# A change to a kernel

A Trainium2 kernel in raw Bass. Each change is traced through the code before it is run; then its result is given, and at the end why.

## The inputs

From the reference program:

~~~python
kernel_name = 'mk_rec_standalone_d1_rec_r8_a6d737'
_drawn_inputs = setup_inputs
def setup_inputs(seed: int=0):
    np.random.seed(seed)
    _w = jnp.asarray
    def _rec_inputs():
        import jax
        import jax.numpy as jnp
        _rk = jax.random.key(seed)
        r_x = -0.000112629 + 1.00026 * jax.random.normal(jax.random.fold_in(_rk, 1), (1024, 50, 300), jnp.float32)
        r_label_embedding = -1.64977e-06 + 0.999867 * jax.random.normal(jax.random.fold_in(_rk, 2), (1024, 200, 300), jnp.float32)
        return (r_x, r_label_embedding)
    r_x, r_label_embedding = _rec_inputs()
    def _L0_rec_setup():
        import jax, jax.numpy as jnp
        import numpy as np
        E, U, C, T, N, B, K = (300, 300, 4, 8, 50, 512, 200)
        P = E * (E - 1) // 2
        PAD = jnp.float32(-2 ** 32 + 1)
        def _attn_pool(x, mask, w_a, b_a, w_b):
            score = jnp.exp((x @ w_a + b_a) @ w_b)
            score = jnp.where(mask == 0, PAD, score)
            p = jax.nn.softmax(score, axis=1)
            return jnp.einsum('bne,bn->be', x, p[..., 0])
        key = jax.random.key(seed)
        ks = jax.random.split(key, 20)
        s = 0.02
        return {'x': jax.random.normal(ks[0], (B, N, E), jnp.float32), 'label_embedding': jax.random.normal(ks[1], (B, K, U), jnp.float32), 'w1': jax.random.normal(ks[2], (E, T), jnp.float32) * s, 'b1': jnp.zeros((T,), jnp.float32), 'w2': jax.random.normal(ks[3], (T, 1), jnp.float32) * s, 'w3': jax.random.normal(ks[4], (E, T), jnp.float32) * s, 'b3': jnp.zeros((T,), jnp.float32), 'w4': jax.random.normal(ks[5], (T, 1), jnp.float32) * s, 'w5': jax.random.normal(ks[6], (2 * E, E), jnp.float32) * s, 'b5': jnp.zeros((E,), jnp.float32), 'w6': jax.random.normal(ks[7], (E, E), jnp.float32) * s, 'b6': jnp.zeros((E,), jnp.float32), 'w7': jax.random.normal(ks[8], (P, E), jnp.float32) * s, 'b7': jnp.zeros((E,), jnp.float32), 'w8': jax.random.normal(ks[9], (2 * E, U), jnp.float32) * s, 'b8': jnp.zeros((U,), jnp.float32), 'v': jax.random.uniform(ks[10], (E, C), jnp.float32)}
    _L0_rec_all = _L0_rec_setup()
    _L0_rec_in = {k: v for k, v in _L0_rec_all.items() if k in ('w1', 'b1', 'w2', 'w3', 'b3', 'w4', 'w5', 'b5', 'w6', 'b6', 'w7', 'b7', 'w8', 'b8', 'v')}
    del _L0_rec_all
    return {'r_x': r_x, 'r_label_embedding': r_label_embedding, 'L0_rec_w1': _L0_rec_in['w1'], 'L0_rec_b1': _L0_rec_in['b1'], 'L0_rec_w2': _L0_rec_in['w2'], 'L0_rec_w3': _L0_rec_in['w3'], 'L0_rec_b3': _L0_rec_in['b3'], 'L0_rec_w4': _L0_rec_in['w4'], 'L0_rec_w5': _L0_rec_in['w5'], 'L0_rec_b5': _L0_rec_in['b5'], 'L0_rec_w6': _L0_rec_in['w6'], 'L0_rec_b6': _L0_rec_in['b6'], 'L0_rec_w7': _L0_rec_in['w7'], 'L0_rec_b7': _L0_rec_in['b7'], 'L0_rec_w8': _L0_rec_in['w8'], 'L0_rec_b8': _L0_rec_in['b8'], 'L0_rec_v': _L0_rec_in['v']}
def setup_inputs(seed=0):
    import zlib
    import numpy as np
    out = dict(_drawn_inputs(seed))
    spreads = {'L0_rec_b1': (0.0, 0.8),
     'L0_rec_b3': (0.0, 0.8),
     'L0_rec_b5': (0.0, 0.1),
     'L0_rec_b6': (0.0, 0.1),
     'L0_rec_b7': (0.0, 0.1),
     'L0_rec_b8': (0.0, 0.1)}
    factors = {'L0_rec_w1': 8.0, 'L0_rec_w2': 8.0, 'L0_rec_w3': 8.0, 'L0_rec_w4': 8.0}
    for name, (base, spread) in spreads.items():
        noise = np.random.default_rng([zlib.crc32(name.encode()), seed]).standard_normal(out[name].shape)
        drawn = base * np.exp(spread * noise) if base else spread * noise
        out[name] = jnp.asarray(drawn.astype(out[name].dtype))
    for name, factor in factors.items():
        out[name] = (out[name] * factor).astype(out[name].dtype)
    return out
~~~

## The kernel

This version passes the check below. Parts that the changes do not touch are left out, as marked.

~~~python
from contextlib import ExitStack
import concourse.bass as bass
import numpy as np
from concourse import mybir
F32 = mybir.dt.float32
U32 = mybir.dt.uint32
BF16 = mybir.dt.bfloat16
ALU = mybir.AluOpType
ACT = mybir.ActivationFunctionType
AX = mybir.AxisListType
P = 128
E = 300
PAD = float(-2 ** 32 + 1)
REST = E - 2 * P
FOLD = 8
QUAD = 4
CUSTOM = (4, 4, 1)
NA, NB, ND = 8, 8, 3
LEFTS = ("A32", "A64", "B32", "B64", "B96", "C")
def unit_table():
    units, buf = [], 0
    for k in range(NA):
# ... lines 23 to 52 left out
    units, _ = unit_table()
# ... lines 54 to 78 left out
LAST_ROWS = 50
UNITS, BUFS = unit_table()
NU = len(UNITS)
OWN = NA + NB + ND
LAST_USE = [max(k for k, u in enumerate(UNITS) if u[1] == b or u[0] == "own" and u[1] == b - 1) for b in range(BUFS)]
NT = sum(u[3] for u in UNITS)
UNIT_TILE = [sum(u[3] for u in UNITS[:k]) for k in range(NU + 1)]
def rec_kernel(nc, x, label, w13, w24, w5, w6, w8, bcols, b8, w7p, vleft, vright, out):
    B, N, _ = x.shape
    K = label.shape[1]
    HID = w24.shape[0]
    VC = vleft.shape[1] // NT
    CHUNKS = [(c * P, min(P, E - c * P)) for c in range((E + P - 1) // P)]
    NCH = len(CHUNKS)
    NBT = B // P
    GB = 2
    G = NBT // GB
    L = GB * P
    NS = 2 * NBT
    GS = 2 * GB
    UB = P // FOLD
    M = 2 * UB
    PARTS = P // 2 // UB
    T = N // FOLD
    TT = PARTS * T
    CUTS = [(0, T)] if T <= 7 else [(0, 7), (7, T)]
    CHUNK = [(j, t0, t1) for j in range(PARTS) for t0, t1 in CUTS]
    XT = max(t1 - t0 for _, t0, t1 in CHUNK)
    XCH = len(CHUNK)
    XROWS = 2 * TT
    XSLOTS = 9
    HALVES = [GS] + [NS - GS] + [0] * (G - 1)
    FIRST = [sum(HALVES[:k]) for k in range(len(HALVES))]
    ROUNDS = [1 << k for k in range(FOLD.bit_length() - 1)]
    LR = 5
    LC = K // LR
    LSLOTS = 13
    SSLOTS = 2
    CSLOTS = 4
    WSLOTS = 3
    WUNITS = 2
    NWB = (NU + WUNITS - 1) // WUNITS
    AHEAD = 2
    WCOLS = WUNITS * QUAD * E
    HEAD_ROWS = 8
    X_UNTIL = 75
    LABEL_FROM = 11
    ctx = ExitStack()
    with ctx:
        def sb(name, shape, dt=F32):
            return ctx.enter_context(nc.sbuf_tensor(name, shape, dt))
        def sem(name):
            return ctx.enter_context(nc.semaphore(name))
        stream = sb("stream", [P, max(XSLOTS * XT, LSLOTS * LR) * E])
        xring = stream[:, 0:XSLOTS * XT * E].rearrange("p (k t e) -> p k t e", k=XSLOTS, t=XT)
        lring = stream[:, 0:LSLOTS * LR * E].rearrange("p (k r e) -> p k r e", k=LSLOTS, r=LR)
        wring = sb("wring", [P, WSLOTS, WCOLS])
        sring = sb("sring", [P, SSLOTS, QUAD * L])
        cring = sb("cring", [P, CSLOTS, QUAD * L])
        hT = sb("hT", [P, G, NCH, L])
        lefts = sb("lefts", [P, len(LEFTS), L])
        f6T = sb("f6T", [P, NCH, L])
        poolT = sb("poolT", [P, 2, NCH, 2, P // 2])
        flat = sb("flat", [P, 2, E])
        flat7 = sb("flat7", [P, GB, E])
        f7T = sb("f7T", [P, GB, NCH, P])
        wts = sb("wts", [P, TT, 2, UB])
        out8 = sb("out8", [P, 2 * GB, E])
        score = sb("score", [P, GB, K])
        w5sb = sb("w5sb", [P, 2 * NCH, E])
        w6sb = sb("w6sb", [P, NCH, E])
        w8sb = sb("w8sb", [P, 2 * NCH, E])
        ubc = sb("ubc", [P, 2, E + 1])
        onehot = sb("onehot", [P, UB])
        both = sb("both", [P, 2, UB])
        headmask = sb("headmask", [P, 2])
        den = sb("den", [P, 2, 2])
        denjunk = sb("denjunk", [P, 2])
        ident = sb("ident", [P, P])
        ones = sb("ones", [1, P])
        brow = sb("brow", [1, E])
        bcol = sb("bcol", [P, 3, NCH])
        gcol = sb("gcol", [P, NT])
        small = sb("small", [P, 3, 2, 3 * TT + 3 * PARTS])
        junk = sb("junk", [P, 2, 2, E], BF16)
        absjunk = sb("absjunk", [P, 2, E], BF16)
        absum = sb("absum", [P, 3, TT])
        masked = sb("masked", [P, 3, TT])
        padv = sb("padv", [P, 1])
        tick = sb("tick", [P, 1])
        w1T = cring[0:HID, 0, 0:2 * E + 2].rearrange("p (k e) -> p k e", k=2)
        w2sb = sb("w2sb", [HID, 2])
        w2bc = sb("w2bc", [HID, 2, P])
        scratch = wring[:].rearrange("p s c -> p (s c)")
        vl, vr, vp = (scratch[:, k * NT * VC:(k + 1) * NT * VC] for k in range(3))
        A_ROWS, B_ROWS = P + 64, P + 96
        C_ROWS, D_ROWS = P + REST - 1, P + 11
        hrows = [nc.dram_tensor(f"hrows{k}", [A_ROWS + B_ROWS + C_ROWS + D_ROWS, L], F32, kind="Internal").ap()
                 for k in range(G)]
        A0, B0, C0 = 0, A_ROWS, A_ROWS + B_ROWS
        D0 = C0 + C_ROWS
        STORES = 2 + -(-C_ROWS // REST) + -(-D_ROWS // 12)
        LEFT_LOADS = 9
        bank = [ctx.enter_context(nc.psum_tensor(f"bank{k}", [P, 512], F32)) for k in range(8)]
        acc, pooled, side = bank[0:4], bank[4:6], bank[6:8]
        setup_in = sem("setup_in")
        v_in = sem("v_in")
        w_in = sem("w_in")
# ... lines 187 to 206 left out
        side_mm = sem("side_mm")
        side_ev = sem("side_ev")
        h_ready = sem("h_ready")
        a_stored = [sem(f"a_stored{g}") for g in range(G)]
# ... lines 211 to 229 left out
        TAIL_STEPS = GB * LC
        ROWS = [(c, t, hd) for c, (_, t0, t1) in enumerate(CHUNK) for t in range(t0, t1) for hd in range(2)]
        def x_rows_by(ph, u):
            if ph == -1:
                return min((u + 1) * HEAD_ROWS, HALVES[0] * XROWS)
            if ph == G:
                return 0
            return HALVES[ph + 1] * XROWS * min(u + 1, X_UNTIL) // X_UNTIL
        def labels_by(ph, u):
            if ph < 1 or u < 0:
                return 0
            if ph == G:
                return min((u + 1) * LR, GB * K)
            return GB * K * max(0, u + 1 - LABEL_FROM) // (NU - LABEL_FROM)
        def x_end(ph, s):
            u = 0
            while x_rows_by(ph, u) < (s + 1) * XROWS:
                u += 1
            return u
        def after_half(ph, u, head, late):
            if ph == G:
                return []
            back = head if ph == -1 else late
            return [FIRST[ph + 1] + s for s in range(HALVES[ph + 1]) if x_end(ph, s) + back == u]
        def last_step(ph):
            return {-1: x_end(-1, GS - 1) + 8, G: TAIL_STEPS}.get(ph, NU)
        EXP, SOFT, MAX, WEIGH = (0, 0), (1, 1), (1, 1), (2, 2)
        POOL, DEN, POOL_OUT = (2, 3), (6, 8), (6, 8)
        TURN, TURN_OUT = (6, 9), (6, 11)
        MIX, MIX_OUT = (6, 12), (6, 14)
        X_LOAD = (3, 4)
        F7_OUT, F7_TURN, F7_TURNED, OUT8, OUT8_OUT = 1, 2, 3, 4, 5
        F6, F6_OUT, OUT8_START = 10, 11, NU - 3
        block = ctx.enter_context(nc.Block())
        @block.sync
        def _(sp):
            def rows_in(dst, src, s):
                full = E // P
                sp.dma_start(dst[:, 0:full, :], src[0:full * P, :].rearrange("(c p) n -> p c n", p=P)).then_inc(s, 16)
                sp.dma_start(dst[0:E - full * P, full, :], src[full * P:E, :]).then_inc(s, 16)
            def x_load(n):
                j, t0, t1 = CHUNK[n % XCH]
                sp.dma_start(xring[:, n % XSLOTS, 0:t1 - t0, :],
                             x_v[n // XCH * PARTS + j, :, t0:t1, :]).then_inc(x_in[n % XSLOTS], 16)
            def l_load(n):
                sp.dma_start(lring[:, n % LSLOTS], label_v[n // LC, :, n % LC]).then_inc(l_in[n % LSLOTS], 16)
            def turned(g, row, pitch, rows, tiles):
                return bass.AP(hrows[g].tensor, row * L, [[L, rows], [pitch * L, tiles], [1, L]])
            def left_load(g):
                sp.wait_ge(h_stored[g], 16 * STORES)
                for k, name in enumerate(LEFTS):
                    dst, s = lefts[:, k, :], left_in
                    if name == "C":
                        for q in range(4):
                            sp.dma_start(dst[32 * q:32 * q + 32], hrows[g][C0:C0 + 32]).then_inc(s, 16)
                    else:
                        row = (A0 if name[0] == "A" else B0) + int(name[1:])
                        sp.dma_start(dst, hrows[g][row:row + P]).then_inc(s, 16)
            def s_load(n):
                g, buf = n // BUFS, n % BUFS
                slot, s = sring[:, n % SSLOTS], s_in[n % SSLOTS]
                if buf == 0:
                    sp.wait_ge(a_stored[g], 16 * 2)
                if buf < OWN:
                    row = (A0 + QUAD * buf if buf < NA else B0 + QUAD * (buf - NA) if buf < NA + NB
                           else D0 + QUAD * (buf - NA - NB))
                    src = bass.AP(hrows[g].tensor, row * L, [[L, P], [1, QUAD * L]])
                    sp.dma_start(slot, src).then_inc(s, 16)
                    if buf == 0:
                        left_load(g)
# ... lines 300 to 302 left out
                if own < 2:
                    j0 = 1 - own
                    if own == 0:
                        half = 0 if left else 64
                        sp.dma_start(tiles[0:64, 0, :], hrows[g][A0 + half:A0 + half + 64]).then_inc(s, 16)
                        sp.dma_start(tiles[64:P, 0, :], hrows[g][B0 + half:B0 + half + 64]).then_inc(s, 16)
                    i0, ni = (0, 3) if own == 0 else (3, 4)
                    for k, (r0, r1) in enumerate(((0, REST), (REST, 2 * REST), (2 * REST, P))):
                        src = turned(g, C0, 0, r1 - r0, ni) if left else turned(g, C0 + 3 * i0 + 1 + k, 3, r1 - r0, ni)
                        sp.dma_start(tiles[r0:r1, j0:j0 + ni, :], src).then_inc(s, 16)
                else:
                    for r in range(4):
                        pitch = 0 if left else 3 * L
                        row = C0 + 40 + r + (0 if left else 3)
                        src = bass.AP(hrows[g].tensor, row * L, [[pitch, 7], [1, L]])
                        sp.dma_start(tiles[7 * r:7 * r + 7, 0, :], src).then_inc(s, 16)
                    row = C0 + (0 if left else 22)
                    sp.dma_start(tiles[28:LAST_ROWS, 0, :], hrows[g][row:row + 22]).then_inc(s, 16)
            sp.dma_start(w1T, w13.rearrange("h (k e) -> h k e", k=2)).then_inc(setup_in, 16)
            sp.dma_start(w2sb[:], w24).then_inc(setup_in, 16)
            for n in range(XSLOTS):
                x_load(n)
            rows_in(w5sb[:, 0:NCH], w5[0:E, :], w_in)
            rows_in(w5sb[:, NCH:2 * NCH], w5[E:2 * E, :], w_in)
            rows_in(w6sb, w6, w_in)
            rows_in(w8sb[:, 0:NCH], w8[0:E, :], w_in)
            rows_in(w8sb[:, NCH:2 * NCH], w8[E:2 * E, :], w_in)
            sp.dma_start(brow[:], b8.rearrange("(o e) -> o e", o=1)).then_inc(w_in, 16)
            sp.dma_start(bcol[:].rearrange("p k c -> p (k c)"), bcols).then_inc(w_in, 16)
            for ph in range(-1, G + 1):
                if ph == 0:
                    for n in range(SSLOTS):
                        s_load(n)
                if ph == 1:
                    sp.wait_ge(x_used, NS)
                    for n in range(LSLOTS):
                        l_load(n)
                for u in range(last_step(ph)):
                    if 0 <= ph < G:
                        for b in [b for b in range(BUFS) if LAST_USE[b] == u]:
                            n = ph * BUFS + b + SSLOTS
                            if n < G * BUFS:
                                sp.wait_ge(c_ready, ph * NU + u + 1)
                                s_load(n)
                    l0 = max(0, ph - 1) * GB * LC
                    for n in range(l0 + labels_by(ph, u - 1) // LR, l0 + labels_by(ph, u) // LR):
                        if n + LSLOTS < NBT * LC:
                            sp.wait_ge(l_used, n + 1)
                            l_load(n + LSLOTS)
                    for s in after_half(ph, u, *X_LOAD):
                        sp.wait_ge(x_used, s + 1)
                        for c in range(XCH):
                            n = s * XCH + c
# ... lines 356 to 358 left out
        def _(pool):
            ki = [0]
            def step(ins):
                ki[0] += 1
                ins.then_inc(consts, 1)
                pool.wait_ge(consts, ki[0])
            step(nc.gpsimd.memset(ident[:], 0.0))
            step(nc.gpsimd.affine_select(out=ident[:], in_=ident[:], compare_op=ALU.not_equal, fill=1.0,
                                         base=0, pattern=[[-1, P]], channel_multiplier=1))
            def rows_out(g):
                pool.wait_ge(h_ready, GS * (g + 1))
                h, dst = hT[:, g], hrows[g]
                pool.dma_start(dst[B0:B0 + P], h[:, 1, :]).then_inc(h_stored[g], 16)
                pool.dma_start(dst[B0 + P:B0 + B_ROWS], h[0:B_ROWS - P, 1, :]).then_inc(h_stored[g], 16)
                for r in range(0, C_ROWS, REST):
                    n = min(REST, C_ROWS - r)
                    pool.dma_start(dst[C0 + r:C0 + r + n], h[0:n, 2, :]).then_inc(h_stored[g], 16)
                for r in range(0, D_ROWS, 12):
                    n = min(12, D_ROWS - r)
                    pool.dma_start(dst[D0 + r:D0 + r + n], h[32:32 + n, 2, :]).then_inc(h_stored[g], 16)
            def scores_out(m):
                pool.wait_ge(l_used, (m + 1) * LC)
                pool.dma_start(out_v[m], score[:, m % GB, :]).then_inc(out_stored[m % GB], 16)
            for g in range(G):
                rows_out(g)
            for m in range(NBT):
                scores_out(m)
            for b in range(GB):
                pool.wait_ge(out_stored[b], 16 * G)
        @block.tensor
        def _(pe):
            ops = [0]
            def side_bank():
                ops[0] += 1
                if ops[0] > 2:
                    pe.wait_ge(side_ev, ops[0] - 2)
                return side[(ops[0] - 1) % 2]
            def turn(src):
                dst = side_bank()
                for c, (o, n) in enumerate(CHUNKS):
                    mm = pe.transpose(dst[0:n, c * P:(c + 1) * P], src[:, o:o + n], ident[:])
                mm.then_inc(side_mm, 1)
            def pool_rows(s):
                if s >= 2:
                    pe.wait_ge(pool_out, s - 1)
                pe.wait_ge(wts_done, 2 * (s + 1))
                dst = pooled[s % 2]
                for t in range(T):
                    for j in range(PARTS):
                        c = next(c for c in range(XCH) if CHUNK[c][0] == j and CHUNK[c][1] <= t < CHUNK[c][2])
                        pe.matmul(dst[j * M:(j + 1) * M, 0:E], wts[:, j * T + t].rearrange("p h b -> p (h b)"),
                                  xring[:, (s * XCH + c) % XSLOTS, t - CHUNK[c][1], :], start=(t == 0), stop=(t == T - 1))
                for j in range(PARTS):
                    mm = pe.matmul(dst[j * M:(j + 1) * M, E:E + 2], both[:].rearrange("p h b -> p (h b)"),
                                   part[s % 3][:, :, j], start=True, stop=True)
                mm.then_inc(x_used, 1)
            def mix(s):
                pe.wait_ge(w_in, 16 * 12)
                dst = side_bank()
                pe.wait_ge(side_ev, ops[0] - 1)
                for c, (o, n) in enumerate(CHUNKS):
                    for q in range(2 * NCH):
                        nk = CHUNKS[q % NCH][1]
                        mm = pe.matmul(dst[0:n, c * P // 2:(c + 1) * P // 2], w5sb[0:nk, q, o:o + n],
                                       poolT[0:nk, s % 2, q % NCH, q // NCH, :],
                                       start=(q == 0), stop=(q == 2 * NCH - 1))
                mm.then_inc(side_mm, 1)
            def linear(g):
                pe.wait_ge(h_ready, GS * (g + 1))
                for o, n in CHUNKS:
                    dst = side_bank()
                    for c, (_, nk) in enumerate(CHUNKS):
                        mm = pe.matmul(dst[0:n, 0:L], w6sb[0:nk, c, o:o + n], hT[0:nk, g, c, :],
                                       start=(c == 0), stop=(c == NCH - 1))
                    mm.then_inc(side_mm, 1)
            def unit(g, u):
                _, _, j0, n = UNITS[u]
                k = g * NU + u
                if u == 0 and g >= 2:
                    pe.wait_ge(f7_out, (g - 1) * GB)
                pe.wait_ge(c_ready, k + 1)
                pe.wait_ge(w7_ready, k + 1)
                first = UNIT_TILE[u - u % WUNITS]
                for j in range(n):
                    t = UNIT_TILE[u] + j
                    rows = P if t < NT - 1 else LAST_ROWS
                    w = wring[0:rows, (g * NWB + u // WUNITS) % WSLOTS, (t - first) * E:(t - first + 1) * E]
                    for b in range(GB):
                        lhs = cring[0:rows, k % CSLOTS, (j0 + j) * L + b * P:(j0 + j) * L + (b + 1) * P]
                        mm = pe.matmul(acc[(g * GB + b) % 4][:, 0:E], lhs, w, start=(t == 0), stop=(t == NT - 1))
                mm.then_inc(c_used, 1)
            def out8_from_f6(m):
                dst, b = pooled[m % GB], m % GB
                pe.matmul(dst[:, 0:E], ones[:], brow[:], start=True, stop=False)
                for c, (_, n) in enumerate(CHUNKS):
                    pe.matmul(dst[:, 0:E], f6T[0:n, c, b * P:(b + 1) * P], w8sb[0:n, c, :], start=False, stop=False)
            def out8_from_f7(m):
                dst, b = pooled[m % GB], m % GB
                for c, (_, n) in enumerate(CHUNKS):
                    mm = pe.matmul(dst[:, 0:E], f7T[0:n, b, c, :], w8sb[0:n, NCH + c, :],
                                   start=False, stop=(c == NCH - 1))
                mm.then_inc(out8_mm, 1)
            pe.wait_ge(setup_in, 32)
            pe.wait_ge(vconsts, 3)
            for hd in range(2):
                pe.matmul(side[hd][:, 0:E + 1], w2bc[:, hd, :], w1T[:, hd, :],
                          start=True, stop=True).then_inc(set_mm, 1)
            pe.wait_ge(consts, 2)
            pe.wait_ge(u_ready, 2)
            pe.wait_ge(vconsts, 6)
            for ph in range(-1, G + 1):
                for u in range(last_step(ph)):
                    if 0 <= ph < G:
                        unit(ph, u)
                    for s in after_half(ph, u, *POOL):
                        pool_rows(s)
                    for s in after_half(ph, u, *TURN):
                        pe.wait_ge(pool_out, s + 1)
                        turn(flat[:, s % 2, :])
                    for s in after_half(ph, u, *MIX):
                        mix(s)
                    if ph >= 1 and u == F7_TURN:
                        for b in range(GB):
                            pe.wait_ge(f7_out, (ph - 1) * GB + b + 1)
                            turn(flat7[:, b, :])
                    if ph >= 1 and u == OUT8:
                        for b in range(GB):
                            pe.wait_ge(side_ev, ops[0] - (GB - 1 - b))
                            out8_from_f7((ph - 1) * GB + b)
                    if 0 <= ph < G and u == F6:
                        linear(ph)
                    if 0 <= ph < G and u == OUT8_START:
                        pe.wait_ge(pool_out, NS)
                        pe.wait_ge(side_ev, ops[0])
                        if ph >= 1:
                            pe.wait_ge(out8_ready, ph * GB)
                        for b in range(GB):
                            out8_from_f6(ph * GB + b)
        @block.scalar
        def _(act):
            ops = [0]
            def side_bank():
                ops[0] += 1
                act.wait_ge(side_mm, ops[0])
                return side[(ops[0] - 1) % 2]
            def cp(dst, src):
                return nc.scalar.activation(dst, src, ACT.Copy)
            def biased(dst, src, col):
                return nc.scalar.activation(dst, src, ACT.Identity, bias=col)
            def absolute(s, q):
                c, t, _ = ROWS[2 * q]
                n, k = s * XCH + c, s * TT + q
                at = CHUNK[c][0] * T + t
                if t == CHUNK[c][1]:
                    act.wait_ge(x_in[n % XSLOTS], 16 * (n // XSLOTS + 1))
                if k >= 2:
                    act.wait_ge(abs_done, k - 1)
                nc.scalar.activation(absjunk[:, k % 2, :], xring[:, n % XSLOTS, t - CHUNK[c][1], :], ACT.Abs,
                                     accum_out=absum[:, s % 3, at:at + 1]).then_inc(abs_done, 1)
            def exps(s):
                act.wait_ge(dots_done, TT * (s + 1))
                for hd in range(2):
                    ins = nc.scalar.activation(expo[s % 3][:, hd, :], dots[s % 3][:, hd, :], ACT.Exp,
                                               bias=ubc[:, hd, E:E + 1])
                ins.then_inc(exp_done, 1)
            def softexp(s):
                k = s % 3
                act.wait_ge(max_done, s + 1)
                nc.scalar.activation(prob[k], expo[k], ACT.Exp).then_inc(prob_raw, 1)
            def pools_out(s):
                act.wait_ge(den_done, 2 * (s + 1))
                nc.scalar.activation(flat[:, s % 2, :], pooled[s % 2][:, 0:E], ACT.Copy,
                                     scale=den[:, s % 2, 1:2]).then_inc(pool_out, 1)
            def pools_turned(s):
                src = side_bank()
                for c, (_, n) in enumerate(CHUNKS):
                    ins = cp(poolT[0:n, s % 2, c].rearrange("p h (j u) -> p h j u", u=UB),
                             src[0:n, c * P:(c + 1) * P].rearrange("p (j h u) -> p h j u", h=2, u=UB))
                ins.then_inc(side_ev, 1)
            def features_out(s):
                src, g, b = side_bank(), s // GS, s % GS * (P // 2)
                for c, (_, n) in enumerate(CHUNKS):
                    ins = biased(hT[0:n, g, c, b:b + P // 2], src[0:n, c * P // 2:(c + 1) * P // 2],
                                 bcol[0:n, 0, c:c + 1])
                ins.then_inc(side_ev, 1)
                act.wait_ge(side_ev, ops[0])
                act.sem_inc(h_ready, 1)
                if s % GS == GS - 1:
                    act.dma_start(hrows[g][A0:A0 + P], hT[:, g, 0, :]).then_inc(a_stored[g], 16)
                    act.dma_start(hrows[g][A0 + P:A0 + A_ROWS], hT[0:A_ROWS - P, g, 0, :]).then_inc(a_stored[g], 16)
            def linear_out():
                for c, (_, n) in enumerate(CHUNKS):
                    src = side_bank()
                    biased(f6T[0:n, c, :], src[0:n, 0:L], bcol[0:n, 1, c:c + 1]).then_inc(side_ev, 1)
            def f7_turned(b):
                src = side_bank()
                for c, (_, n) in enumerate(CHUNKS):
                    ins = biased(f7T[0:n, b, c, :], src[0:n, c * P:(c + 1) * P], bcol[0:n, 2, c:c + 1])
                ins.then_inc(side_ev, 1)
            def w7_load(n):
                g, k = n // NWB, n % NWB
                a, z = UNIT_TILE[k * WUNITS] * E, UNIT_TILE[min((k + 1) * WUNITS, NU)] * E
                if n >= WSLOTS:
                    before = n - WSLOTS
                    act.wait_ge(c_used, before // NWB * NU + min((before % NWB + 1) * WUNITS, NU))
                act.dma_start(wring[:, n % WSLOTS, 0:z - a], w7p[:, a:z]).then_inc(w7_in[n % WSLOTS], 16)
            def w7_scale(k):
                g, u = k // NU, k % NU
                n = g * NWB + u // WUNITS
                first = UNIT_TILE[u - u % WUNITS]
                if u % WUNITS == 0:
                    act.wait_ge(w7_in[n % WSLOTS], 16 * (n // WSLOTS + 1))
                for t in range(UNIT_TILE[u], UNIT_TILE[u + 1]):
                    w = wring[:, n % WSLOTS, (t - first) * E:(t - first + 1) * E]
                    ins = nc.scalar.activation(w, w, ACT.Copy, scale=gcol[:, t:t + 1])
                ins.then_inc(w7_ready, 1)
            act.dma_start(vl, vleft).then_inc(v_in, 16)
            act.dma_start(vr, vright).then_inc(v_in, 16)
            act.wait_ge(u_ready, 2)
            for ph in range(-1, G + 1):
                if ph == 0:
                    act.wait_ge(g_ready, 2)
                    for n in range(2):
                        w7_load(n)
                    for k in range(AHEAD):
                        w7_scale(k)
                for u in range(last_step(ph)):
# ... lines 586 to 592 left out
                    if 0 <= ph < G:
                        if u % WUNITS == 0 and ph * NWB + u // WUNITS + 2 < G * NWB:
                            w7_load(ph * NWB + u // WUNITS + 2)
                        if ph * NU + u + AHEAD < G * NU:
                            w7_scale(ph * NU + u + AHEAD)
                    for s in after_half(ph, u, *POOL_OUT):
                        pools_out(s)
                    for s in after_half(ph, u, *TURN_OUT):
                        pools_turned(s)
                    for s in after_half(ph, u, *MIX_OUT):
                        act.wait_ge(w_in, 16 * 12)
                        features_out(s)
                    if ph >= 1 and u == F7_OUT:
                        act.wait_ge(c_used, ph * NU)
                        for b in range(GB):
                            m = (ph - 1) * GB + b
                            cp(flat7[:, b, :], acc[m % 4][:, 0:E]).then_inc(f7_out, 1)
                    if ph >= 1 and u == F7_TURNED:
                        for b in range(GB):
                            f7_turned(b)
                    if ph >= 1 and u == OUT8_OUT:
                        for b in range(GB):
                            m = (ph - 1) * GB + b
                            act.wait_ge(out8_mm, m + 1)
                            if m >= 2 * GB:
                                act.wait_ge(l_used, (m - 2 * GB + 1) * LC)
                            cp(out8[:, m % (2 * GB), :], pooled[b][:, 0:E]).then_inc(out8_ready, 1)
                    if 0 <= ph < G and u == F6_OUT:
                        linear_out()
        @block.vector
        def _(dve):
            nc.vector.memset(ones[:], 1.0).then_inc(vconsts, 1)
            nc.vector.memset(padv[:], PAD).then_inc(vconsts, 1)
            dve.wait_ge(setup_in, 32)
            nc.vector.tensor_copy(w2bc[:], w2sb[:].unsqueeze(2).to_broadcast([HID, 2, P])).then_inc(vconsts, 1)
# ... lines 628 to 632 left out
            dve.wait_ge(g_ready, 1)
            nc.vector.tensor_reduce(gcol[:], vp.rearrange("p (t c) -> p t c", c=VC), AX.X, ALU.add).then_inc(g_ready, 1)
            dve.wait_ge(u_ready, 2)
            dve.wait_ge(consts, 2)
# ... lines 637 to 640 left out
            dve.wait_ge(vconsts, 5)
            nc.vector.tensor_copy(both[:], onehot[:].unsqueeze(1).to_broadcast([P, 2, UB])).then_inc(vconsts, 1)
            dve.wait_ge(vconsts, 6)
            def score_row(s, r):
# ... lines 645 to 655 left out
                if r % 2 == 1:
                    ins.then_inc(dots_done, 1)
            LINKS = 3 + 2 * len(ROUNDS)
            def linked(ins, n, j):
                ins.then_inc(link, 1)
                dve.wait_ge(link, n * LINKS + j)
            def carry():
                nc.vector.memset(tick[:], 0.0)
# ... lines 664 to 681 left out
            def weights(n):
                k = n % 3
                dve.wait_ge(prob_raw, n + 1)
                if n >= 1:
                    dve.wait_ge(x_used, n)
                nc.vector.tensor_tensor(
                    wts[:], prob[k].rearrange("p h t -> p t h").unsqueeze(3).to_broadcast([P, TT, 2, UB]),
                    onehot[:].unsqueeze(1).unsqueeze(1).to_broadcast([P, TT, 2, UB]), ALU.mult).then_inc(wts_done, 1)
                nc.vector.tensor_reduce(part[k], by_part(prob[k]), AX.X, ALU.add).then_inc(wts_done, 1)
            def denominators(n):
                dve.wait_ge(x_used, n + 1)
                nc.vector.scalar_tensor_tensor(
                    out=denjunk[:], in0=pooled[n % 2][:, E:E + 2], scalar=1.0, in1=headmask[:], op0=ALU.mult,
                    op1=ALU.mult, accum_out=den[:, n % 2, 0:1]).then_inc(den_done, 1)
                dve.wait_ge(den_done, 2 * n + 1)
                nc.vector.reciprocal(den[:, n % 2, 1:2], den[:, n % 2, 0:1]).then_inc(den_done, 1)
            def products(g, u):
# ... lines 699 to 701 left out
                if u == 0:
                    dve.wait_ge(h_ready, GS * (g + 1))
                dve.wait_ge(s_in[nb % SSLOTS], 16 * landed(g, buf))
                if left == "own":
                    dve.wait_ge(s_in[(nb + 1) % SSLOTS], 16 * landed(g, buf + 1))
                if k >= CSLOTS:
                    dve.wait_ge(c_used, k - CSLOTS + 1)
# ... lines 709 to 718 left out
            def loads_of(buf):
                return 1 if buf < OWN else (5, 5, 3, 3, 5, 5)[buf - OWN]
            def landed(g, buf):
                n = g * BUFS + buf
                return sum(loads_of(k % BUFS) for k in range(n % SSLOTS, n + 1, SSLOTS))
            def label_row(m, q):
# ... lines 725 to 735 left out
                if r == LR - 1:
                    ins.then_inc(l_used, 1)
            for ph in range(-1, G + 1):
                for u in range(last_step(ph)):
# ... lines 740 to 751 left out
def kernel(**inputs):
# ... lines 753 to 755 left out
    par = lambda name: given["L0_rec_" + name]
# ... lines 757 to 761 left out
    def by_row(a, index):
        taken = a[np.where(full, index, 0)]
        taken[~full] = 0
        return np.ascontiguousarray(taken.transpose(1, 0, 2).reshape(P, -1))
    def cols(b):
        padded = np.zeros((3 * P,), b.dtype)
        padded[:E] = b
        return padded.reshape(3, P).T
# ... lines 770 to 773 left out
    arrays = {
        "x": padded_x,
        "label": given["r_label_embedding"],
        "w13": np.concatenate([par("w1").T, par("b1")[:, None], par("w3").T, par("b3")[:, None]], 1),
        "w24": np.concatenate([par("w2"), par("w4")], 1),
        "w5": par("w5"),
        "w6": par("w6"),
        "w8": par("w8"),
        "bcols": np.concatenate([cols(par("b5")), cols(par("b6")), cols(par("b7"))], 1),
        "b8": par("b8"),
        "w7p": by_row(par("w7"), pair),
        "vleft": by_row(par("v"), left),
        "vright": by_row(par("v"), right),
    }
    arrays = {f"in_{name}": np.ascontiguousarray(a) for name, a in arrays.items()}
    nc = bacc.Bacc("TRN2", target_bir_lowering=False, num_devices=1)
    args = [nc.dram_tensor(name, a.shape, mybir.dt.from_np(a.dtype), kind="ExternalInput").ap()
            for name, a in arrays.items()]
    users, labels = given["r_label_embedding"].shape[:2]
    args.append(nc.dram_tensor("scores", (users, labels), F32, kind="ExternalOutput").ap())
# ... lines 794 to 797 left out
~~~

## The check

Each version is built for the chip and then run in the instruction-level simulator with its race detector on. The run must end, and the outputs must be finite and agree with the reference within bounds. A version can fail by a data race, a semaphore race, a deadlock, NaN or inf, wrong values, a read of memory that it has not written, or a refusal by the build. The simulator fills memory that was never written with NaN and refuses most reads of bytes that still belong to an earlier tile. The race detector takes semaphore waits and drains, with what follows from them, as order. Queue order serves between TensorE's matmuls and transposes, except in the row-tile case below; on another engine it does not order a compute instruction's write after an earlier compute instruction's read, whatever the distance. It also counts as data races, when nothing orders them, two engines on one PSUM bank and 32-partition quadrant, reads included; two matmuls from different row tiles of one tiling mode into one bank and quadrant; and two Pool instructions in which different Q7 cores both read or both write the same 16 partitions, the cores being counted from each operand's start partition. A wait on an engine's compute instruction covers its earlier compute instructions. Most reads of SBUF or PSUM bytes last written under another tensor's name are refused, padding included.

## Change 1, to the kernel above

~~~diff
--- before.py
+++ after.py
@@ -83,7 +83,7 @@
 LAST_USE = [max(k for k, u in enumerate(UNITS) if u[1] == b or u[0] == "own" and u[1] == b - 1) for b in range(BUFS)]
 NT = sum(u[3] for u in UNITS)
 UNIT_TILE = [sum(u[3] for u in UNITS[:k]) for k in range(NU + 1)]
-def rec_kernel(nc, x, label, w13, w24, w5, w6, w8, bcols, b8, w7p, vleft, vright, out):
+def rec_kernel(nc, x, label, w13, w24, w5, w6t, w8, bcols, b8, w7p, vleft, vright, out):
     B, N, _ = x.shape
     K = label.shape[1]
     HID = w24.shape[0]
@@ -113,7 +113,7 @@
     LR = 5
     LC = K // LR
     LSLOTS = 13
-    SSLOTS = 2
+    SSLOTS = 3
     CSLOTS = 4
     WSLOTS = 3
     WUNITS = 2
@@ -137,8 +137,7 @@
         cring = sb("cring", [P, CSLOTS, QUAD * L])
         hT = sb("hT", [P, G, NCH, L])
         lefts = sb("lefts", [P, len(LEFTS), L])
-        f6T = sb("f6T", [P, NCH, L])
-        poolT = sb("poolT", [P, 2, NCH, 2, P // 2])
+        poolT = sb("poolT", [P, NCH, 2, L])
         flat = sb("flat", [P, 2, E])
         flat7 = sb("flat7", [P, GB, E])
         f7T = sb("f7T", [P, GB, NCH, P])
@@ -146,7 +145,7 @@
         out8 = sb("out8", [P, 2 * GB, E])
         score = sb("score", [P, GB, K])
         w5sb = sb("w5sb", [P, 2 * NCH, E])
-        w6sb = sb("w6sb", [P, NCH, E])
+        w68 = sb("w68", [P, NCH, E])
         w8sb = sb("w8sb", [P, 2 * NCH, E])
         ubc = sb("ubc", [P, 2, E + 1])
         onehot = sb("onehot", [P, UB])
@@ -156,6 +155,7 @@
         denjunk = sb("denjunk", [P, 2])
         ident = sb("ident", [P, P])
         ones = sb("ones", [1, P])
+        b8row = sb("b8row", [1, E])
         brow = sb("brow", [1, E])
         bcol = sb("bcol", [P, 3, NCH])
         gcol = sb("gcol", [P, NT])
@@ -171,6 +171,7 @@
         w2bc = sb("w2bc", [HID, 2, P])
         scratch = wring[:].rearrange("p s c -> p (s c)")
         vl, vr, vp = (scratch[:, k * NT * VC:(k + 1) * NT * VC] for k in range(3))
+        w6T = scratch[:, 3 * NT * VC:3 * NT * VC + NCH * E].rearrange("p (c e) -> p c e", e=E)
         A_ROWS, B_ROWS = P + 64, P + 96
         C_ROWS, D_ROWS = P + REST - 1, P + 11
         hrows = [nc.dram_tensor(f"hrows{k}", [A_ROWS + B_ROWS + C_ROWS + D_ROWS, L], F32, kind="Internal").ap()
@@ -252,14 +253,15 @@
             back = head if ph == -1 else late
             return [FIRST[ph + 1] + s for s in range(HALVES[ph + 1]) if x_end(ph, s) + back == u]
         def last_step(ph):
-            return {-1: x_end(-1, GS - 1) + 8, G: TAIL_STEPS}.get(ph, NU)
-        EXP, SOFT, MAX, WEIGH = (0, 0), (1, 1), (1, 1), (2, 2)
-        POOL, DEN, POOL_OUT = (2, 3), (6, 8), (6, 8)
-        TURN, TURN_OUT = (6, 9), (6, 11)
-        MIX, MIX_OUT = (6, 12), (6, 14)
-        X_LOAD = (3, 4)
+            return {-1: x_end(-1, GS - 1) + 12, G: TAIL_STEPS}.get(ph, NU)
+        EXP, SOFT, MAX, WEIGH = (0, 0), (3, 1), (2, 1), (3, 2)
+        POOL, DEN, POOL_OUT = (3, 3), (6, 8), (7, 8)
+        TURN, TURN_OUT = (7, 9), (8, 11)
+        MIX, MIX_OUT = (8, 12), (11, 14)
+        X_LOAD = (4, 4)
+        W68 = 9
         F7_OUT, F7_TURN, F7_TURNED, OUT8, OUT8_OUT = 1, 2, 3, 4, 5
-        F6, F6_OUT, OUT8_START = 10, 11, NU - 3
+        OUT8_START = NU - 3
         block = ctx.enter_context(nc.Block())
         @block.sync
         def _(sp):
@@ -324,10 +326,10 @@
                 x_load(n)
             rows_in(w5sb[:, 0:NCH], w5[0:E, :], w_in)
             rows_in(w5sb[:, NCH:2 * NCH], w5[E:2 * E, :], w_in)
-            rows_in(w6sb, w6, w_in)
+            rows_in(w6T, w6t, w_in)
             rows_in(w8sb[:, 0:NCH], w8[0:E, :], w_in)
             rows_in(w8sb[:, NCH:2 * NCH], w8[E:2 * E, :], w_in)
-            sp.dma_start(brow[:], b8.rearrange("(o e) -> o e", o=1)).then_inc(w_in, 16)
+            sp.dma_start(b8row[:], b8.rearrange("(o e) -> o e", o=1)).then_inc(w_in, 16)
             sp.dma_start(bcol[:].rearrange("p k c -> p (k c)"), bcols).then_inc(w_in, 16)
             for ph in range(-1, G + 1):
                 if ph == 0:
@@ -412,25 +414,31 @@
                     mm = pe.matmul(dst[j * M:(j + 1) * M, E:E + 2], both[:].rearrange("p h b -> p (h b)"),
                                    part[s % 3][:, :, j], start=True, stop=True)
                 mm.then_inc(x_used, 1)
-            def mix(s):
-                pe.wait_ge(w_in, 16 * 12)
-                dst = side_bank()
-                pe.wait_ge(side_ev, ops[0] - 1)
-                for c, (o, n) in enumerate(CHUNKS):
+            def mix(s0, n_half):
+                b0, nb = s0 % GS * (P // 2), n_half * (P // 2)
+                pe.wait_ge(side_ev, ops[0])
+                for o, n in CHUNKS:
+                    dst = side_bank()
                     for q in range(2 * NCH):
                         nk = CHUNKS[q % NCH][1]
-                        mm = pe.matmul(dst[0:n, c * P // 2:(c + 1) * P // 2], w5sb[0:nk, q, o:o + n],
-                                       poolT[0:nk, s % 2, q % NCH, q // NCH, :],
+                        mm = pe.matmul(dst[0:n, 0:nb], w5sb[0:nk, q, o:o + n],
+                                       poolT[0:nk, q % NCH, q // NCH, b0:b0 + nb],
                                        start=(q == 0), stop=(q == 2 * NCH - 1))
-                mm.then_inc(side_mm, 1)
-            def linear(g):
-                pe.wait_ge(h_ready, GS * (g + 1))
+                    mm.then_inc(side_mm, 1)
+            def fold_w8():
+                pe.wait_ge(w_in, 16 * 12)
                 for o, n in CHUNKS:
                     dst = side_bank()
                     for c, (_, nk) in enumerate(CHUNKS):
-                        mm = pe.matmul(dst[0:n, 0:L], w6sb[0:nk, c, o:o + n], hT[0:nk, g, c, :],
+                        mm = pe.matmul(dst[0:n, 0:E], w6T[0:nk, c, o:o + n], w8sb[0:nk, c, :],
                                        start=(c == 0), stop=(c == NCH - 1))
                     mm.then_inc(side_mm, 1)
+                dst = side_bank()
+                pe.matmul(dst[0:1, 0:E], ones[:, 0:1], b8row[:], start=True, stop=False)
+                for c, (_, nk) in enumerate(CHUNKS):
+                    mm = pe.matmul(dst[0:1, 0:E], bcol[0:nk, 1, c:c + 1], w8sb[0:nk, c, :],
+                                   start=False, stop=(c == NCH - 1))
+                mm.then_inc(side_mm, 1)
             def unit(g, u):
                 _, _, j0, n = UNITS[u]
                 k = g * NU + u
@@ -448,10 +456,10 @@
                         mm = pe.matmul(acc[(g * GB + b) % 4][:, 0:E], lhs, w, start=(t == 0), stop=(t == NT - 1))
                 mm.then_inc(c_used, 1)
             def out8_from_f6(m):
-                dst, b = pooled[m % GB], m % GB
+                dst, g, b = pooled[m % GB], m // GB, m % GB
                 pe.matmul(dst[:, 0:E], ones[:], brow[:], start=True, stop=False)
                 for c, (_, n) in enumerate(CHUNKS):
-                    pe.matmul(dst[:, 0:E], f6T[0:n, c, b * P:(b + 1) * P], w8sb[0:n, c, :], start=False, stop=False)
+                    pe.matmul(dst[:, 0:E], hT[0:n, g, c, b * P:(b + 1) * P], w68[0:n, c, :], start=False, stop=False)
             def out8_from_f7(m):
                 dst, b = pooled[m % GB], m % GB
                 for c, (_, n) in enumerate(CHUNKS):
@@ -472,11 +480,16 @@
                         unit(ph, u)
                     for s in after_half(ph, u, *POOL):
                         pool_rows(s)
+                    if ph == -1 and u == W68:
+                        fold_w8()
                     for s in after_half(ph, u, *TURN):
                         pe.wait_ge(pool_out, s + 1)
                         turn(flat[:, s % 2, :])
                     for s in after_half(ph, u, *MIX):
-                        mix(s)
+                        if ph == -1:
+                            mix(s, 1)
+                        elif s % GS == GS - 1:
+                            mix(s - GS + 1, GS)
                     if ph >= 1 and u == F7_TURN:
                         for b in range(GB):
                             pe.wait_ge(f7_out, (ph - 1) * GB + b + 1)
@@ -485,11 +498,9 @@
                         for b in range(GB):
                             pe.wait_ge(side_ev, ops[0] - (GB - 1 - b))
                             out8_from_f7((ph - 1) * GB + b)
-                    if 0 <= ph < G and u == F6:
-                        linear(ph)
                     if 0 <= ph < G and u == OUT8_START:
                         pe.wait_ge(pool_out, NS)
-                        pe.wait_ge(side_ev, ops[0])
+                        pe.wait_ge(h_ready, GS * (ph + 1))
                         if ph >= 1:
                             pe.wait_ge(out8_ready, ph * GB)
                         for b in range(GB):
@@ -530,26 +541,28 @@
                 nc.scalar.activation(flat[:, s % 2, :], pooled[s % 2][:, 0:E], ACT.Copy,
                                      scale=den[:, s % 2, 1:2]).then_inc(pool_out, 1)
             def pools_turned(s):
-                src = side_bank()
+                src, b = side_bank(), s % GS * (P // 2)
                 for c, (_, n) in enumerate(CHUNKS):
-                    ins = cp(poolT[0:n, s % 2, c].rearrange("p h (j u) -> p h j u", u=UB),
+                    ins = cp(poolT[0:n, c, :, b:b + P // 2].rearrange("p h (j u) -> p h j u", u=UB),
                              src[0:n, c * P:(c + 1) * P].rearrange("p (j h u) -> p h j u", h=2, u=UB))
                 ins.then_inc(side_ev, 1)
-            def features_out(s):
-                src, g, b = side_bank(), s // GS, s % GS * (P // 2)
-                for c, (_, n) in enumerate(CHUNKS):
-                    ins = biased(hT[0:n, g, c, b:b + P // 2], src[0:n, c * P // 2:(c + 1) * P // 2],
-                                 bcol[0:n, 0, c:c + 1])
-                ins.then_inc(side_ev, 1)
-                act.wait_ge(side_ev, ops[0])
-                act.sem_inc(h_ready, 1)
-                if s % GS == GS - 1:
-                    act.dma_start(hrows[g][A0:A0 + P], hT[:, g, 0, :]).then_inc(a_stored[g], 16)
-                    act.dma_start(hrows[g][A0 + P:A0 + A_ROWS], hT[0:A_ROWS - P, g, 0, :]).then_inc(a_stored[g], 16)
-            def linear_out():
+            def features_out(s0, n_half):
+                g, b0, nb = s0 // GS, s0 % GS * (P // 2), n_half * (P // 2)
                 for c, (_, n) in enumerate(CHUNKS):
                     src = side_bank()
-                    biased(f6T[0:n, c, :], src[0:n, 0:L], bcol[0:n, 1, c:c + 1]).then_inc(side_ev, 1)
+                    biased(hT[0:n, g, c, b0:b0 + nb], src[0:n, 0:nb], bcol[0:n, 0, c:c + 1]).then_inc(side_ev, 1)
+                    if c == 0 and s0 % GS + n_half == GS:
+                        act.wait_ge(side_ev, ops[0])
+                        act.dma_start(hrows[g][A0:A0 + P], hT[:, g, 0, :]).then_inc(a_stored[g], 16)
+                        act.dma_start(hrows[g][A0 + P:A0 + A_ROWS], hT[0:A_ROWS - P, g, 0, :]).then_inc(a_stored[g], 16)
+                act.wait_ge(side_ev, ops[0])
+                act.sem_inc(h_ready, n_half)
+            def folded_out():
+                for c, (_, n) in enumerate(CHUNKS):
+                    src = side_bank()
+                    cp(w68[0:n, c, :], src[0:n, 0:E]).then_inc(side_ev, 1)
+                src = side_bank()
+                cp(brow[:], src[0:1, 0:E]).then_inc(side_ev, 1)
             def f7_turned(b):
                 src = side_bank()
                 for c, (_, n) in enumerate(CHUNKS):
@@ -597,11 +610,16 @@
                             w7_scale(ph * NU + u + AHEAD)
                     for s in after_half(ph, u, *POOL_OUT):
                         pools_out(s)
+                    if ph == -1 and u == W68:
+                        folded_out()
                     for s in after_half(ph, u, *TURN_OUT):
                         pools_turned(s)
                     for s in after_half(ph, u, *MIX_OUT):
                         act.wait_ge(w_in, 16 * 12)
-                        features_out(s)
+                        if ph == -1:
+                            features_out(s, 1)
+                        elif s % GS == GS - 1:
+                            features_out(s - GS + 1, GS)
                     if ph >= 1 and u == F7_OUT:
                         act.wait_ge(c_used, ph * NU)
                         for b in range(GB):
@@ -617,8 +635,6 @@
                             if m >= 2 * GB:
                                 act.wait_ge(l_used, (m - 2 * GB + 1) * LC)
                             cp(out8[:, m % (2 * GB), :], pooled[b][:, 0:E]).then_inc(out8_ready, 1)
-                    if 0 <= ph < G and u == F6_OUT:
-                        linear_out()
         @block.vector
         def _(dve):
             nc.vector.memset(ones[:], 1.0).then_inc(vconsts, 1)
@@ -777,7 +793,7 @@
         "w13": np.concatenate([par("w1").T, par("b1")[:, None], par("w3").T, par("b3")[:, None]], 1),
         "w24": np.concatenate([par("w2"), par("w4")], 1),
         "w5": par("w5"),
-        "w6": par("w6"),
+        "w6t": par("w6").T,
         "w8": par("w8"),
         "bcols": np.concatenate([cols(par("b5")), cols(par("b6")), cols(par("b7"))], 1),
         "b8": par("b8"),
~~~

### Trace

**Step 1. The hunks, in order.**
- Signature: `w6` becomes `w6t`.
- `SSLOTS` goes 2 → 3. This touches `sring`, `s_in`, `s_load` and `landed`.
- `f6T` is removed and `poolT` becomes `[P, NCH, 2, L]`.
- `w6sb` becomes `w68`, `b8row` is new, and `w6T` is a view of `wring`.
- The head offsets of the schedule change, `last_step(-1)` grows, `W68 = 9` is new, and `F6`/`F6_OUT` go.
- SP loads `w6T` and `b8row`.
- PE: `mix` takes three side-bank operations. `fold_w8` replaces `linear`. `out8_from_f6` reads `hT`, `w68` and `brow`. The `OUT8_START` waits change.
- ACT: `pools_turned`, `features_out` and `folded_out` change, `linear_out` goes, and `h_ready` rises by `n_half`.
- Host: `w6` is passed transposed.

**Step 2. Constants.** B = 1024 gives NBT = 8, G = 4, L = 256, NS = 16, GS = 4 and HALVES = [4, 12, 0, 0, 0]. N padded to 56 gives T = 7, TT = 28, XROWS = 56 and XCH = 4. The pair count is 44850 = 350·128 + 50, so NT = 351, and VC = 4.

**Step 3. Does SBUF still hold?** Bytes per partition:
- stream 78000, wring 28800, sring 12288, cring 16384, hT 12288, lefts 6144, poolT 6144: 160048.
- flat 2400, flat7 2400, f7T 3072, wts 3584, out8 4800, score 1600: 177904.
- w5sb 7200, w68 3600, w8sb 7200, ubc 2408: 198312.
- onehot, both, headmask, den, denjunk 224; ident and ones 1024; b8row and brow 2400; bcol 36; gcol 1404: 203400.
- small 2304, junk 2400, absjunk 1200, absum and masked 672, padv and tick 8, w2sb 8, w2bc 1024: 211016.

The Trainium skill gives about 208 KiB usable, 212992 bytes. About 1.9 KiB remain for padding, so the sum fits if no left-out line allocates more.

**Step 4. Is `w6T` safe inside `wring`?** It covers columns 4212 to 5111 of 7200, beyond `vl`, `vr` and `vp` (0 to 4211). PE waits `w_in` ≥ 192, and the DMAs number 5·2 + 2 = 12. The first `w7_load` over these bytes comes in phase 0 on ACT, after `folded_out` has waited `side_mm` for every fold matmul. That wait closes it.

**Step 5. Is the fold algebra right?** `w6T[k, m]` = w6[m, k], so the product is w6 @ w8. The bias row is b8 + b6 @ w8 from `bcol[.., 1, c]`. The old f6 used `ACT.Identity`, so it is linear and the fold is exact. `w68` and `brow` are covered by `side_ev` before `h_ready` rises. Values agree.

**Step 6. Phase -1 order on the side banks.** `x_end(-1, s)` = 6, 13, 20, 27.
- PE: fold at 9, turns at 13, 20, 27, 34, mixes at 14, 21, 28, 35.
- ACT: folded at 9, turned at 14, 21, 28, 35, features at 17, 24, 31, 38. `last_step` = 39 reaches 38.

The order is the same on both engines. `mix(0, 1)` at PE step 14 now takes three side banks. Its third `side_bank()` waits for the first chunk's evacuation, which is ACT step 17. Does ACT between 14 and 17 need later PE work? `softexp(1)` at 16 needs DVE's `max_done`. The X chunks 9 to 12 need only `x_used` ≥ 1, given at PE step 9. No `w7_load` runs in this phase. ACT reaches 17 on the printed lines, and PE goes on.

**Step 7. `SSLOTS = 3`.** `landed` sums `loads_of` over `range(n % SSLOTS, n + 1, SSLOTS)`, which follows three slots. A reload waits `c_ready` for the buffer three back. With BUFS = 25 (19 plus six), buffer 0 of the next group, and `left_load` with it, is now issued after `LAST_USE[22]`, the middle own unit. Whether a later unit reads `lefts` depends on `unit_table`, left out. The pairs 19/20, 21/22, 23/24 suggest only the last own unit follows.

**Step 8. `poolT` reuse in phase 0.** `x_rows_by(0, u)` = 672·(u+1)//75 and `x_end` = 6, 12, 18, 24, 31, ... for s = 4, 5, 6, 7, 8. `pools_turned(8)` at ACT step 42 overwrites columns 0 to 63. `features_out(4, 4)` at ACT step 38 has by then waited `side_mm` for the whole mix. No overwrite race, provided both engines get there.

**Step 9. Do they get there?** For s = 7, `x_end` = 24: 672·25//75 = 224 = 4·56, while u = 23 gives 215. The ratio 4/12 of 75 makes this 24 whatever T is. So:
- PE turn at 33, ACT turned at 35.
- PE `mix(4, 4)` at 24 + 12 = 36.
- ACT `features_out(4, 4)` at 24 + 14 = 38.

PE at step 36 runs `unit(0, 36)` first, which brings `c_used` to 37. Then comes the mix. Let X be the side operations so far. `pe.wait_ge(side_ev, ops[0])` needs X, met by ACT step 35. Chunk 0 needs `side_ev` ≥ X-1 and chunk 1 needs ≥ X. Chunk 2 makes `ops` X+3 and waits `side_ev` ≥ X+1. That increment is the evacuation of chunk 0 of this same mix, made by `features_out` at ACT step 38.

**Step 10. Can ACT reach `features_out` at step 38?** Within a step ACT runs, ahead of `features_out`,

`if u % WUNITS == 0 and ph * NWB + u // WUNITS + 2 < G * NWB: w7_load(ph * NWB + u // WUNITS + 2)`

At u = 38 this is even, so it runs `w7_load(21)`. With n ≥ WSLOTS, `before` = 18 and the wait is `c_used` ≥ min(19·2, NU) = 38. `c_used` rises once per unit, and value 38 belongs to unit 37. PE is still inside step 36 with `c_used` = 37. `features_out` stands below that load in program order, so ACT cannot evacuate first.

PE waits for ACT's evacuation and ACT waits for PE's unit 37: a closed cycle. No other engine increments `side_ev` or `c_used`.

**Step 11. Does the old code show the same count?** The old `mix` used one side bank and waited only `side_ev` ≥ ops-1, the turn evacuated at step 35. PE then went on to unit 37 and ACT's load passed. The old three-operation `linear` sat at PE step 10 with `linear_out` at ACT step 11. ACT's load at step 10 needs `c_used` ≥ 10, already met, and step 11 is odd and has no load. The cycle is therefore new.

**Step 12. Remaining places.** `OUT8_START` waits `pool_out` ≥ 16 and `h_ready` ≥ 4·(ph+1), which covers the new operands. The `a_stored` DMAs follow a `side_ev` wait that covers all columns of chunk 0. Neither is a fault.

**Step 13. Weighing.** The cycle at PE step 36 and ACT step 38 of phase 0 rests on printed waits and holds on every schedule. The SBUF sum is tight but fits, and the `lefts` question comes only at the end of the phase. The forecast is that the run stops in a deadlock during phase 0.

Verdict before the run: it deadlocks (chance of passing: 4 in 100).

### Result

The version deadlocked.

~~~text
DeadlockException: Deadlock detected!
simulate(): machine quiescent with 39 timeline(s) still parked — deadlock:
  core 0 I-10287: parked on SemWait { wait: SyncWait { sync_type: semaphore, id: 159, ant_name: Some("c_used"), wait_mode: sem_ge_imm, wait_value: Some(38), wait_reg: None }, receive_overhead_ns: 7 }
  core 0 I-1123: parked on SemWait { wait: SyncWait { sync_type: semaphore, id: 149, ant_name: Some("h_ready"), wait_mode: sem_ge_imm, wait_value: Some(8), wait_reg: None }, receive_overhead_ns: 8 }
  core 0 I-145: parked on SemWait { wait: SyncWait { sync_type: semaphore, id: 145, ant_name: Some("x_used"), wait_mode: sem_ge_imm, wait_value: Some(10), wait_reg: None }, receive_overhead_ns: 0 }
[cut]
~~~

## Trying a fix

Steps 9 and 10 found this. I-10287 is parked on `c_used` ≥ 38, the count that ACT's `w7_load(21)` also asks for at step 38, ahead of the evacuation that PE's `mix(4, 4)` awaits. `h_ready` ≥ 8 is `rows_out(1)` waiting for those features. Mixing half 15 (steps 86/88) likely repeats it.

~~~diff
--- before.py
+++ after.py
@@ -258,5 +258,5 @@
         POOL, DEN, POOL_OUT = (3, 3), (6, 8), (7, 8)
         TURN, TURN_OUT = (7, 9), (8, 11)
-        MIX, MIX_OUT = (8, 12), (11, 14)
+        MIX, MIX_OUT = (8, 12), (11, 13)
         X_LOAD = (4, 4)
         W68 = 9
~~~

Phase 0 then mixes at PE steps 36, 61 and 86 and evacuates at ACT steps 37, 62 and 87. The last loads up to there ask `c_used` ≥ 36, 62 and 86, all reached before or inside the mixing step. The turns stay at ACT steps 35, 60 and 85, so the bank order holds. Left-out DVE lines could close another cycle, and the larger `SSLOTS` has not yet run past a group's end; both look unlikely. Chance of passing: 84 in 100.

The patched version passed the check.

The message does not by itself name the engine of I-10287: `dve.wait_ge(c_used, k - CSLOTS + 1)` also asks for 38 when `k` is 41, if the left-out line counts `k` in units as PE does. Either wait stays parked because PE is held in step 36; that ACT's wait closes the cycle follows from the printed order of its step 38.

The run confirms that the one-step move ends the deadlock and that neither `SSLOTS = 3` nor the left-out DVE lines stop the patched version in the simulator; it was not run on a chip. The patch cures the fault and adds no wait. It gives up one step of distance between each late mix and its evacuation, and keeps the whole change. Its single value also mends the mix of half 15, whose repeat no run showed alone.

## Why change 1 failed

The deciding rule comes from the code: two in-order instruction streams whose semaphore waits cross cannot go on. At an even step u of phase 0 a `w7_load` can ask for the unit of PE's step u-1, so a mix that needs an evacuation midway must not stand two steps before it when that later step is even, nor three or more steps before it while such loads run.

Before the change a mix took one side bank and waited for nothing of its own evacuation, so the same two-step distance was harmless. A chip would hang too; the Trainium skill (Debugging Trainium Hangs) names unsatisfiable waits as a cause. No chip was run.

The trace in hindsight. The forecast of a deadlock was right, and steps 9 and 10 decided it.

The result settles step 3's doubt, since the kernel was built and simulated. Step 7 rested on the left-out `unit_table` and on a guessed pairing. The first run stops before that point, but the patched version keeps `SSLOTS = 3` and passes, so in the simulator `lefts` is not overwritten too early. Step 2's padding of N to 56 and VC = 4 also rest on left-out lines. So does step 6 in part, although it speaks of the printed lines: the loop lines that call `softexp` on ACT and those of DVE's phase loop are left out. The patched run passes through that phase and bears its conclusion out. The trace worked through the late mix of s = 7 alone; the mix of half 15, at steps 86 and 88, has the same even evacuation step, while that of half 11, at steps 61 and 63, does not.

To carry over. When a change makes one step take more rotating PSUM banks than there are, so that it needs its own evacuation midway, list every wait the evacuating engine meets before that evacuation. Check that none needs a later step of the blocked engine.
